# Reordered tile-1 transposes and one-hot builds, new PSUM banks for the final layer 1, and finer layer-2 and layer-3 waits in the hand-synchronised DLRM kernel

A Trainium2 kernel in raw Bass, reviewed for correctness before it was run.

## The reference

~~~python
import numpy as np
import jax
import jax.numpy as jnp
def _softmax(x, axis=-1):
    return jax.nn.softmax(x, axis=axis)
def _gelu(x):
    return jax.nn.gelu(x, approximate=True)
def _silu(x):
    return jax.nn.silu(x)
def _sigmoid(x):
    return jax.nn.sigmoid(x)
def _layernorm(x, axis=-1, eps=1e-05):
    m = jnp.mean(x, axis=axis, keepdims=True)
    v = jnp.var(x, axis=axis, keepdims=True)
    return (x - m) / jnp.sqrt(v + eps)
def _scatter_add(tgt, idx, src, axis=0):
    return tgt.at[idx].add(src)
def _segment_sum(src, seg, n):
    return jax.ops.segment_sum(src, seg, n)
kernel_name = 'mk_dlrm_tower_d1_rec_r8_8c864c'
def setup_inputs(seed: int=0):
    np.random.seed(seed)
    _w = jnp.asarray
    def _rec_inputs():
        import jax
        import jax.numpy as jnp
        _tk = jax.random.key(seed)
        dense_ctx = jax.random.normal(jax.random.fold_in(_tk, 190), (2048, 16), jnp.float32)
        ids = jnp.stack([jax.random.randint(jax.random.fold_in(_tk, 200 + f), (2048,), 0, v, jnp.int32) for f, v in enumerate([12500, 1000, 1250, 1000, 1000, 12500, 1000, 12500, 125000, 1000, 1250, 12500, 1250, 1250, 12500, 1000, 1250, 1250, 1250, 1000, 1000, 1000, 12500, 12500, 1250, 12500, 1250])], axis=1)
        tbl_0 = 0.05 * jax.random.normal(jax.random.fold_in(_tk, 500 + 0), (12500, 128), jnp.float32)
        tbl_1 = 0.05 * jax.random.normal(jax.random.fold_in(_tk, 500 + 1), (1000, 128), jnp.float32)
        tbl_2 = 0.05 * jax.random.normal(jax.random.fold_in(_tk, 500 + 2), (1250, 128), jnp.float32)
        tbl_3 = 0.05 * jax.random.normal(jax.random.fold_in(_tk, 500 + 3), (1000, 128), jnp.float32)
        tbl_4 = 0.05 * jax.random.normal(jax.random.fold_in(_tk, 500 + 4), (1000, 128), jnp.float32)
        tbl_5 = 0.05 * jax.random.normal(jax.random.fold_in(_tk, 500 + 5), (12500, 128), jnp.float32)
        tbl_6 = 0.05 * jax.random.normal(jax.random.fold_in(_tk, 500 + 6), (1000, 128), jnp.float32)
        tbl_7 = 0.05 * jax.random.normal(jax.random.fold_in(_tk, 500 + 7), (12500, 128), jnp.float32)
        tbl_8 = 0.05 * jax.random.normal(jax.random.fold_in(_tk, 500 + 8), (125000, 128), jnp.float32)
        tbl_9 = 0.05 * jax.random.normal(jax.random.fold_in(_tk, 500 + 9), (1000, 128), jnp.float32)
        tbl_10 = 0.05 * jax.random.normal(jax.random.fold_in(_tk, 500 + 10), (1250, 128), jnp.float32)
        tbl_11 = 0.05 * jax.random.normal(jax.random.fold_in(_tk, 500 + 11), (12500, 128), jnp.float32)
        tbl_12 = 0.05 * jax.random.normal(jax.random.fold_in(_tk, 500 + 12), (1250, 128), jnp.float32)
        tbl_13 = 0.05 * jax.random.normal(jax.random.fold_in(_tk, 500 + 13), (1250, 128), jnp.float32)
        tbl_14 = 0.05 * jax.random.normal(jax.random.fold_in(_tk, 500 + 14), (12500, 128), jnp.float32)
        tbl_15 = 0.05 * jax.random.normal(jax.random.fold_in(_tk, 500 + 15), (1000, 128), jnp.float32)
        tbl_16 = 0.05 * jax.random.normal(jax.random.fold_in(_tk, 500 + 16), (1250, 128), jnp.float32)
        tbl_17 = 0.05 * jax.random.normal(jax.random.fold_in(_tk, 500 + 17), (1250, 128), jnp.float32)
        tbl_18 = 0.05 * jax.random.normal(jax.random.fold_in(_tk, 500 + 18), (1250, 128), jnp.float32)
        tbl_19 = 0.05 * jax.random.normal(jax.random.fold_in(_tk, 500 + 19), (1000, 128), jnp.float32)
        tbl_20 = 0.05 * jax.random.normal(jax.random.fold_in(_tk, 500 + 20), (1000, 128), jnp.float32)
        tbl_21 = 0.05 * jax.random.normal(jax.random.fold_in(_tk, 500 + 21), (1000, 128), jnp.float32)
        tbl_22 = 0.05 * jax.random.normal(jax.random.fold_in(_tk, 500 + 22), (12500, 128), jnp.float32)
        tbl_23 = 0.05 * jax.random.normal(jax.random.fold_in(_tk, 500 + 23), (12500, 128), jnp.float32)
        tbl_24 = 0.05 * jax.random.normal(jax.random.fold_in(_tk, 500 + 24), (1250, 128), jnp.float32)
        tbl_25 = 0.05 * jax.random.normal(jax.random.fold_in(_tk, 500 + 25), (12500, 128), jnp.float32)
        tbl_26 = 0.05 * jax.random.normal(jax.random.fold_in(_tk, 500 + 26), (1250, 128), jnp.float32)
        _rk = jax.random.fold_in(_tk, 7)
        W_top1 = 0.0521996 * jax.random.normal(jax.random.fold_in(_tk, 801), (367, 512), jnp.float32)
        W_top2 = 0.0441942 * jax.random.normal(jax.random.fold_in(_tk, 802), (512, 256), jnp.float32)
        W_top3 = 0.0625 * jax.random.normal(jax.random.fold_in(_tk, 803), (256, 1), jnp.float32)
        b_top1 = jnp.zeros((512,), jnp.float32)
        b_top2 = jnp.zeros((256,), jnp.float32)
        return (dense_ctx, ids, tbl_0, tbl_1, tbl_2, tbl_3, tbl_4, tbl_5, tbl_6, tbl_7, tbl_8, tbl_9, tbl_10, tbl_11, tbl_12, tbl_13, tbl_14, tbl_15, tbl_16, tbl_17, tbl_18, tbl_19, tbl_20, tbl_21, tbl_22, tbl_23, tbl_24, tbl_25, tbl_26, W_top1, b_top1, W_top2, b_top2, W_top3)
    dense_ctx, ids, tbl_0, tbl_1, tbl_2, tbl_3, tbl_4, tbl_5, tbl_6, tbl_7, tbl_8, tbl_9, tbl_10, tbl_11, tbl_12, tbl_13, tbl_14, tbl_15, tbl_16, tbl_17, tbl_18, tbl_19, tbl_20, tbl_21, tbl_22, tbl_23, tbl_24, tbl_25, tbl_26, W_top1, b_top1, W_top2, b_top2, W_top3 = _rec_inputs()
    def _L0_rec_setup():
        import jax, jax.numpy as jnp
        import numpy as np
        def _tri_indices(num_feas):
            return np.array([i * num_feas + j for j in range(1, num_feas) for i in range(j)], dtype=np.int32)
        key = jax.random.key(seed)
        batch, num_feas, embed_dim = (2048, 27, 128)
        inputs = jax.random.normal(key, (batch, num_feas, embed_dim), dtype=jnp.float32)
        return {'inputs': inputs, 'num_feas': num_feas}
    _L0_rec_all = _L0_rec_setup()
    _L0_rec_in = {k: v for k, v in _L0_rec_all.items() if k in ()}
    del _L0_rec_all
    return {'dense_ctx': dense_ctx, 'ids': ids, 'tbl_0': tbl_0, 'tbl_1': tbl_1, 'tbl_2': tbl_2, 'tbl_3': tbl_3, 'tbl_4': tbl_4, 'tbl_5': tbl_5, 'tbl_6': tbl_6, 'tbl_7': tbl_7, 'tbl_8': tbl_8, 'tbl_9': tbl_9, 'tbl_10': tbl_10, 'tbl_11': tbl_11, 'tbl_12': tbl_12, 'tbl_13': tbl_13, 'tbl_14': tbl_14, 'tbl_15': tbl_15, 'tbl_16': tbl_16, 'tbl_17': tbl_17, 'tbl_18': tbl_18, 'tbl_19': tbl_19, 'tbl_20': tbl_20, 'tbl_21': tbl_21, 'tbl_22': tbl_22, 'tbl_23': tbl_23, 'tbl_24': tbl_24, 'tbl_25': tbl_25, 'tbl_26': tbl_26, 'W_top1': W_top1, 'b_top1': b_top1, 'W_top2': W_top2, 'b_top2': b_top2, 'W_top3': W_top3}
def reference(dense_ctx, ids, tbl_0, tbl_1, tbl_2, tbl_3, tbl_4, tbl_5, tbl_6, tbl_7, tbl_8, tbl_9, tbl_10, tbl_11, tbl_12, tbl_13, tbl_14, tbl_15, tbl_16, tbl_17, tbl_18, tbl_19, tbl_20, tbl_21, tbl_22, tbl_23, tbl_24, tbl_25, tbl_26, W_top1, b_top1, W_top2, b_top2, W_top3):
    import jax
    import jax.numpy as jnp
    def _L0_rec_ref(inputs, num_feas):
        import jax, jax.numpy as jnp
        import numpy as np
        def _tri_indices(num_feas):
            return np.array([i * num_feas + j for j in range(1, num_feas) for i in range(j)], dtype=np.int32)
        dot = jnp.einsum('bnd,bmd->bnm', inputs, inputs)
        idx = jnp.asarray(_tri_indices(num_feas))
        flat = dot.reshape(inputs.shape[0], num_feas * num_feas)
        return flat[:, idx]
    e = jnp.stack([tbl_0[ids[:, 0]], tbl_1[ids[:, 1]], tbl_2[ids[:, 2]], tbl_3[ids[:, 3]], tbl_4[ids[:, 4]], tbl_5[ids[:, 5]], tbl_6[ids[:, 6]], tbl_7[ids[:, 7]], tbl_8[ids[:, 8]], tbl_9[ids[:, 9]], tbl_10[ids[:, 10]], tbl_11[ids[:, 11]], tbl_12[ids[:, 12]], tbl_13[ids[:, 13]], tbl_14[ids[:, 14]], tbl_15[ids[:, 15]], tbl_16[ids[:, 16]], tbl_17[ids[:, 17]], tbl_18[ids[:, 18]], tbl_19[ids[:, 19]], tbl_20[ids[:, 20]], tbl_21[ids[:, 21]], tbl_22[ids[:, 22]], tbl_23[ids[:, 23]], tbl_24[ids[:, 24]], tbl_25[ids[:, 25]], tbl_26[ids[:, 26]]], axis=1)
    z = _L0_rec_ref(e, 27)
    z = z.reshape(z.shape[0], -1)
    h = jnp.concatenate([z, dense_ctx], axis=1)
    h = jnp.maximum(h @ W_top1 + b_top1, 0.0)
    h = jnp.maximum(h @ W_top2 + b_top2, 0.0)
    y = h @ W_top3
    return y
_drawn_inputs = setup_inputs
def setup_inputs(seed=0):
    import zlib
    import numpy as np
    out = dict(_drawn_inputs(seed))
    spreads = {'b_top1': (0.0, 0.1), 'b_top2': (0.0, 0.1)}
    factors = {}
    for name, (base, spread) in spreads.items():
        noise = np.random.default_rng([zlib.crc32(name.encode()), seed]).standard_normal(out[name].shape)
        drawn = base * np.exp(spread * noise) if base else spread * noise
        out[name] = jnp.asarray(drawn.astype(out[name].dtype))
    for name, factor in factors.items():
        out[name] = (out[name] * factor).astype(out[name].dtype)
    return out
~~~

## The kernel before

This version passed the check below.

~~~python
from contextlib import ExitStack
import concourse.bass as bass
from concourse import mybir
F32 = mybir.dt.float32
F16 = mybir.dt.float16
BF16 = mybir.dt.bfloat16
I32 = mybir.dt.int32
ALU = mybir.AluOpType
ACT = mybir.ActivationFunctionType
P = 128
BATCH = 2048
FEATS = 27
DIM = 128
DENSE = 16
HID1, HID2 = 512, 256
TILES = 2
COLS = TILES * P
PAIRS = BATCH // COLS
ONEHOT = [[3, 4], [9, 15], [19, 20]]
STEPS = len(ONEHOT)
TABLES = [range(2 * i, 2 * i + len(step)) for i, step in enumerate(ONEHOT)]
LAST_TABLES = [step[-1] for step in TABLES]
OH_FEATS = [f for step in ONEHOT for f in step]
OH_ROWS = 1000
CHUNKS = 8
OH_P = OH_ROWS // CHUNKS
PARTS = 3
GATHERED = [f for f in range(FEATS) if f not in OH_FEATS]
NG = len(GATHERED)
FPB = 4
BANKS = [GATHERED[k:k + FPB] for k in range(0, NG, FPB)]
NB = len(BANKS)
SPM, MPU = 4, 4
QUAD = 32
RUN = COLS // SPM
UNITS = P // SPM // MPU
I_ROWS = 28
M_DOT = (SPM - 1) * QUAD + I_ROWS
PJ = FEATS - 1
BLOCKS = [[26, 24, 14], [22, 20, 16, 6], [18, 12, 10, 8, 4, 2]]
FIRST = [0, 0, DENSE]
DENSE_CHUNK = len(FIRST) - 1
POOL_CHUNK = 1
KROWS = [first + sum(2 * r for r in chunk) for first, chunk in zip(FIRST, BLOCKS)]
Z_PLACES = [(r, c, FIRST[c] + sum(2 * x for x in chunk[:n]))
            for c, chunk in enumerate(BLOCKS) for n, r in enumerate(chunk)]
assert max(KROWS) <= P and sorted(r for r, _, _ in Z_PLACES) == list(range(2, FEATS, 2))
M1, M2 = HID1 // P, HID2 // P
USE_L1 = list(range(1, 1 + M1))
USE_L2 = list(range(1 + M1, 1 + M1 + M2))
USE_L3 = 1 + M1 + M2
MLP_USES = USE_L3 + 1
W1_LOADS = 2 * len(Z_PLACES) + 1
def runs(feats):
    out = []
    for i, f in enumerate(feats):
        if out and f == out[-1][1] + out[-1][2]:
            out[-1][2] += 1
        else:
            out.append([i, f, 1])
    return out
def mlp_before(n, use):
    return MLP_USES // 2 * n + use // 2
def turn_half(t, k):
    return (NB * t + k) % 2
def turns_before(j, t, k):
    return NB * j + (NB * t + k) // 2
def turns_of(j, t, half):
    return NB * j + (NB * (t + 1) - 1 - half) // 2 + 1
def dots_until(j, t):
    return TILES * (UNITS // 2) * j + UNITS // 2 * t
def wait_if(eng, sem, value):
    if isinstance(value, int) and value <= 0:
        return
    eng.wait_ge(sem, value)
def dlrm(nc, inp, z_dram, y_dram):
    with ExitStack() as ctx:
        def sb(name, shape, dt=F32):
            return ctx.enter_context(nc.sbuf_tensor(name, shape, dt))
        def bank(name):
            return ctx.enter_context(nc.psum_tensor(name, [P, 512], F32))
        def sem(name):
            return ctx.enter_context(nc.semaphore(name))
        ids = sb("ids", [P, TILES, FEATS], I32)
        ids_all = sb("ids_all", [P, PAIRS, TILES * FEATS], I32)
        ids16 = sb("ids16", [P, PAIRS, TILES * FEATS], F16)
        rows = [sb(f"rows{t}", [P, NG, DIM]) for t in range(TILES)]
        embT = sb("embT", [P, TILES, P, QUAD])
        raw = [sb(f"raw{x}", [P, CHUNKS, DIM]) for x in range(len(OH_FEATS))]
        rest = [sb(f"rest{i}", [P, CHUNKS, DIM]) for i in range(2)]
        table = [sb(f"table{x}", [P, CHUNKS, PARTS, DIM], BF16) for x in range(len(OH_FEATS))]
        row_ids = sb("row_ids", [P, CHUNKS], I32)
        row_idsf = sb("row_idsf", [P, CHUNKS])
        spread = [sb(f"spread{i}", [P, 2, COLS], F16) for i in range(STEPS)]
        onehot = [sb(f"onehot{x}", [P, CHUNKS, COLS], BF16) for x in range(len(OH_FEATS))]
        dots = sb("dots", [P, PJ, RUN])
        zT = sb("zT", [P, len(KROWS), COLS])
        z_lastT = sb("z_lastT", [P, len(KROWS), COLS])
        h1T = sb("h1T", [P, M1, COLS])
        h2T = sb("h2T", [P, M2, COLS])
        y = sb("y", [1, BATCH])
        ident = sb("ident", [P, P])
        ident16 = sb("ident16", [P, P], F16)
        dense = sb("dense", [P, TILES, DENSE])
        w1 = sb("w1", [P, len(KROWS), HID1])
        w2 = sb("w2", [P, M1, HID2])
        w3 = sb("w3", [P, M2])
        b1 = sb("b1", [P, M1])
        b2 = sb("b2", [P, M2])
        ps_turn = [bank(f"ps_turn{i}") for i in range(2)]
        ps_dot = [bank(f"ps_dot{i}") for i in range(2)]
        ps_mlp = [bank(f"ps_mlp{i}") for i in range(2)]
        ps_spread = bank("ps_spread")
        ps_pick = bank("ps_pick")
        ids_loaded = [sem(f"ids_loaded{t}") for t in range(TILES)]
        ids_all_loaded = sem("ids_all_loaded")
        ids16_ready = sem("ids16_ready")
        rows_free = sem("rows_free")
        gathered = [[sem(f"gathered{t}_{k}") for k in range(NB)] for t in range(TILES)]
        turned = [sem(f"turned{i}") for i in range(2)]
        turn_taken = [sem(f"turn_taken{i}") for i in range(2)]
        raw_loaded = [sem(f"raw_loaded{x}") for x in range(len(OH_FEATS))]
        high_ready = sem("high_ready")
        rest_ready = sem("rest_ready")
        mid_ready = sem("mid_ready")
        low_ready = sem("low_ready")
        spread_done = sem("spread_done")
        spread_taken = sem("spread_taken")
        onehot_ready = sem("onehot_ready")
        picked = sem("picked")
        pick_taken = sem("pick_taken")
        dotted = [sem(f"dotted{i}") for i in range(2)]
        dot_taken = [sem(f"dot_taken{i}") for i in range(2)]
        z_stored = sem("z_stored")
        z_loaded = sem("z_loaded")
        z_last_loaded = [sem(f"z_last_loaded{c}") for c in range(len(KROWS))]
        dense_loaded = sem("dense_loaded")
        dense_turned = sem("dense_turned")
        l1_done = sem("l1_done")
        l2_done = sem("l2_done")
        l3_done = sem("l3_done")
        mlp_taken = [sem(f"mlp_taken{i}") for i in range(2)]
        y_stored = sem("y_stored")
        ident_zero = sem("ident_zero")
        ident_ready = sem("ident_ready")
        ident16_ready = sem("ident16_ready")
        row_ids_made = sem("row_ids_made")
        row_ids_ready = sem("row_ids_ready")
        w1_zero = sem("w1_zero")
        tails_zero = sem("tails_zero")
        w1_loaded = sem("w1_loaded")
        w2_loaded = sem("w2_loaded")
        w3_loaded = sem("w3_loaded")
        bias_loaded = sem("bias_loaded")
        ids_v = inp["ids"].rearrange("(j p t) f -> j p t f", p=P, t=TILES)
        dense_v = inp["dense_ctx"].rearrange("(j p t) k -> j p t k", p=P, t=TILES)
        LAST_BANKS = [ps_mlp[USE_L1[0] % 2], ps_mlp[USE_L1[1] % 2], ps_turn[0], ps_turn[1]]
        def z_view(j):
            return z_dram[j].rearrange("(j i c) -> i j c", i=I_ROWS, c=COLS)
        def load_last(eng, chunks):
            for r, c, at in Z_PLACES:
                if c in chunks:
                    eng.dma_start(z_lastT[at:at + 2 * r, c, :], z_view(PAIRS - 1)[0:r, r - 2:r, :],
                                  ).then_inc(z_last_loaded[c], 16)
        block = ctx.enter_context(nc.Block())
        @block.gpsimd
        def _(pool):
            nc.gpsimd.memset(ident[:, :], 0.0).then_inc(ident_zero, 1)
            pool.wait_ge(ident_zero, 1)
            nc.gpsimd.affine_select(out=ident[:, :], in_=ident[:, :], compare_op=ALU.not_equal, fill=1.0,
                                    base=0, pattern=[[-1, P]], channel_multiplier=1).then_inc(ident_ready, 1)
            nc.gpsimd.iota(row_ids[:, :], pattern=[[1, CHUNKS]], base=0,
                           channel_multiplier=CHUNKS).then_inc(row_ids_made, 1)
            nc.gpsimd.memset(w1[:, :, :], 0.0).then_inc(w1_zero, 1)
            def gather_pair(j):
                for t in range(TILES):
                    pool.wait_ge(ids_loaded[t], 16 * (j + 1))
                    for k, feats in enumerate(BANKS):
                        if not isinstance(j, int):
                            pool.wait_ge(turned[turn_half(t, k)], turns_before(j - 1, t, k) + 1)
                            pool.sem_inc(rows_free, 1)
                        for f in feats:
                            nc.gpsimd.indirect_dma_start(
                                rows[t][:, GATHERED.index(f), :], None, inp[f"tbl_{f}"],
                                bass.IndirectOffsetOnAxis(ap=ids[:, t, f:f + 1], axis=0),
                            ).then_inc(gathered[t][k], 16)
            gather_pair(0)
            with pool.Fori(1, PAIRS) as j:
                gather_pair(j)
            pool.wait_ge(z_stored, 16 * SPM * (PAIRS - 1 + TILES))
            load_last(nc.gpsimd, [POOL_CHUNK])
        @block.sync
        def _(sp):
            def load_ids(j, t):
                sp.dma_start(ids[:, t, :], ids_v[j, :, t, :]).then_inc(ids_loaded[t], 16)
            def load_dense(j):
                wait_if(sp, dense_turned, j)
                sp.dma_start(dense[:, :, :], dense_v[j]).then_inc(dense_loaded, 16)
            def refill_ids(j):
                for t in range(TILES):
                    sp.wait_ge(turned[turn_half(t, NB - 1)], turns_before(j, t, NB - 1) + 1)
                    load_ids(j + 1, t)
            def bounce(j):
                for i in range(2):
                    sp.wait_ge(dot_taken[i], dots_until(j, TILES))
                z = z_view(j)
                for s in range(SPM):
                    sp.dma_start(z[:, :, s * RUN:(s + 1) * RUN],
                                 dots[s * QUAD:s * QUAD + I_ROWS, :, :]).then_inc(z_stored, 16)
                sp.wait_ge(z_stored, 16 * SPM * (j + 1))
                for r, c, at in Z_PLACES:
                    sp.dma_start(zT[at:at + 2 * r, c, :], z[0:r, r - 2:r, :]).then_inc(z_loaded, 16)
            def bounce_last():
                z = z_view(PAIRS - 1)
                for t in range(TILES):
                    for i in range(2):
                        sp.wait_ge(dot_taken[i], dots_until(PAIRS - 1, t + 1))
                    for s in range(SPM):
                        at = s * RUN + t * QUAD
                        sp.dma_start(z[:, :, at:at + QUAD], dots[s * QUAD:s * QUAD + I_ROWS, :, t * QUAD:(t + 1) * QUAD],
                                     ).then_inc(z_stored, 16)
                sp.wait_ge(z_stored, 16 * SPM * (PAIRS - 1 + TILES))
                load_last(nc.sync, [c for c in range(len(KROWS)) if c != POOL_CHUNK])
            for t in range(TILES):
                load_ids(0, t)
            sp.dma_start(ids_all[:, :, :], inp["ids"].rearrange("(j p t) f -> p j (t f)", p=P, t=TILES)).then_inc(ids_all_loaded, 16)
            for x, f in enumerate(OH_FEATS):
                sp.dma_start(raw[x][0:OH_P, :, :],
                             inp[f"tbl_{f}"].rearrange("(p c) d -> p c d", c=CHUNKS)).then_inc(raw_loaded[x], 16)
                if x == 3:
                    load_dense(0)
            sp.wait_ge(w1_zero, 1)
            for r, c, at in Z_PLACES:
                for j in (r - 1, r):
                    first = at + j - (r - 1)
                    sp.dma_start(w1[first:first + 2 * j - 1:2, c, :],
                                 inp["W_top1"][j * (j - 1) // 2:j * (j - 1) // 2 + j, :]).then_inc(w1_loaded, 16)
            sp.dma_start(w1[0:DENSE, DENSE_CHUNK, :], inp["W_top1"][FEATS * PJ // 2:, :]).then_inc(w1_loaded, 16)
            sp.dma_start(w2[:, :, :], inp["W_top2"].rearrange("(k p) n -> p k n", p=P)).then_inc(w2_loaded, 16)
            for m in range(M1):
                sp.dma_start(b1[:, m:m + 1], inp["b_top1"][m * P:(m + 1) * P].rearrange("(p o) -> p o", o=1)).then_inc(bias_loaded, 16)
            for m in range(M2):
                sp.dma_start(b2[:, m:m + 1], inp["b_top2"][m * P:(m + 1) * P].rearrange("(p o) -> p o", o=1)).then_inc(bias_loaded, 16)
                sp.dma_start(w3[:, m:m + 1], inp["W_top3"][m * P:(m + 1) * P, :]).then_inc(w3_loaded, 16)
            refill_ids(0)
            bounce(0)
            with sp.Fori(1, PAIRS - 1) as j:
                refill_ids(j)
                load_dense(j)
                bounce(j)
            load_dense(PAIRS - 1)
            bounce_last()
            sp.wait_ge(mlp_taken[USE_L3 % 2], mlp_before(PAIRS - 1, USE_L3) + 1)
            sp.dma_start(y_dram, y[:, :]).then_inc(y_stored, 16)
            sp.wait_ge(y_stored, 16)
        def high_bits(x):
            return x[0:OH_P, :, :].bitcast(BF16)[:, :, 1::2]
        def take_turned(eng, copy, j, t, k):
            half = turn_half(t, k)
            eng.wait_ge(turned[half], turns_before(j, t, k) + 1)
            for at, f, n in runs(BANKS[k]):
                last = copy(embT[:, t, :, f:f + n].rearrange("d p f -> d f p"),
                            ps_turn[half][:, at * P:(at + n) * P].rearrange("d (f p) -> d f p", f=n))
            last.then_inc(turn_taken[half], 1)
        def take_dots(eng, copy, j, t, u):
            half = u % 2
            if t == 0 and u < 2:
                wait_if(eng, z_stored, 16 * SPM * j)
            eng.wait_ge(dotted[half], dots_until(j, t) + u // 2 + 1)
            src = ps_dot[half][:, :].rearrange("p (q c) -> p q c", q=MPU)
            for s in range(SPM):
                at = slice(s * QUAD, s * QUAD + I_ROWS)
                first = t * QUAD + u * MPU
                last = copy(dots[at, :, first:first + MPU].rearrange("p j q -> p q j"), src[at, :, s * PJ:(s + 1) * PJ])
            last.then_inc(dot_taken[half], 1)
        @block.scalar
        def _(act):
            def take_spread(j, step):
                act.wait_ge(spread_done, STEPS * j + step + 1)
                n = len(ONEHOT[step])
                nc.scalar.copy(spread[step][:, 0:n, :],
                               ps_spread[:, 0:n * COLS].rearrange("p (x c) -> p x c", x=n)).then_inc(spread_taken, 1)
            def take_picked(j, step):
                act.wait_ge(picked, STEPS * j + step + 1)
                feats = ONEHOT[step]
                n = len(feats)
                by = feats[-1] - feats[0] if n > 1 else 1
                for t in range(TILES):
                    last = nc.scalar.copy(
                        embT[:, t, :, feats[0]:feats[-1] + 1:by].rearrange("d p f -> d f p"),
                        ps_pick[:, 0:n * COLS].rearrange("d (f t p) -> d t f p", f=n, t=TILES)[:, t, :, :])
                last.then_inc(pick_taken, 1)
            def layer1(n, m, src=None):
                half = USE_L1[m] % 2
                act.wait_ge(l1_done, M1 * n + m + 1)
                nc.scalar.activation(h1T[:, m, :], (src or ps_mlp[half])[:, 0:COLS], ACT.Relu,
                                     bias=b1[:, m:m + 1]).then_inc(mlp_taken[half], 1)
            def layer2(n, m):
                half = USE_L2[m] % 2
                act.wait_ge(l2_done, M2 * n + m + 1)
                nc.scalar.activation(h2T[:, m, :], ps_mlp[half][:, 0:COLS], ACT.Relu,
                                     bias=b2[:, m:m + 1]).then_inc(mlp_taken[half], 1)
            def turned_bank(j, t, k):
                take_turned(act, nc.scalar.copy, j, t, k)
            def dots_unit(j, t, u):
                take_dots(act, nc.scalar.copy, j, t, u)
            def high_part(x):
                act.wait_ge(raw_loaded[x], 16)
                nc.scalar.copy(table[x][0:OH_P, :, 0, :], high_bits(raw[x])).then_inc(high_ready, 1)
            def mid_part(x):
                act.wait_ge(rest_ready, x + 1)
                nc.scalar.copy(table[x][0:OH_P, :, 1, :], high_bits(rest[x % 2])).then_inc(mid_ready, 1)
            def second_half(j, mlp, ahead):
                if ahead:
                    take_spread(j + 1, 0)
                dots_unit(j, 0, 0)
                for k in range(0, NB, 2):
                    dots_unit(j, 0, k + 2)
                    if mlp and k == 2:
                        layer1(j - 1, 0)
                    turned_bank(j, 1, k)
                if mlp:
                    layer1(j - 1, 1)
                dots_unit(j, 1, 0)
                if mlp and ahead:
                    layer1(j - 1, 2)
                dots_unit(j, 1, 2)
                if mlp and ahead:
                    layer1(j - 1, 3)
                if ahead:
                    take_spread(j + 1, 1)
                dots_unit(j, 1, 4)
                if mlp and ahead:
                    layer2(j - 1, 0)
                    layer2(j - 1, 1)
                dots_unit(j, 1, 6)
            def pair(j):
                act.wait_ge(dotted[1], dots_until(j, 0))
                take_picked(j, 0)
                turned_bank(j, 0, 0)
                take_spread(j, 2)
                take_picked(j, 1)
                turned_bank(j, 0, 2)
                turned_bank(j, 0, 4)
                take_picked(j, 2)
            take_spread(0, 0)
            high_part(0)
            mid_part(0)
            take_spread(0, 1)
            take_spread(0, 2)
            for x in (1, 2):
                high_part(x)
                mid_part(x)
            turned_bank(0, 0, 0)
            for x in range(1, NB):
                if x + 2 < len(OH_FEATS):
                    high_part(x + 2)
                if x in LAST_TABLES:
                    take_picked(0, LAST_TABLES.index(x))
                if x + 2 < len(OH_FEATS):
                    mid_part(x + 2)
                turned_bank(0, 0, x)
            act.wait_ge(bias_loaded, 16 * (M1 + M2))
            second_half(0, False, True)
            with act.Fori(1, PAIRS - 1) as j:
                pair(j)
                second_half(j, True, True)
            pair(PAIRS - 1)
            second_half(PAIRS - 1, True, False)
            for m in range(2, M1):
                layer1(PAIRS - 2, m)
            for m in range(M2):
                layer2(PAIRS - 2, m)
            for m in range(M1):
                layer1(PAIRS - 1, m, LAST_BANKS[m])
            for m in range(M2):
                layer2(PAIRS - 1, m)
        @block.vector
        def _(dve):
            nc.vector.memset(embT[:, :, :, FEATS:], 0.0).then_inc(tails_zero, 1)
            dve.wait_ge(ident_ready, 1)
            nc.vector.tensor_copy(ident16[:, :], ident[:, :]).then_inc(ident16_ready, 1)
            dve.wait_ge(row_ids_made, 1)
            nc.vector.tensor_copy(row_idsf[:, :], row_ids[:, :]).then_inc(row_ids_ready, 1)
            dve.wait_ge(ids_all_loaded, 16)
            nc.vector.tensor_copy(ids16[:, :, :], ids_all[:, :, :]).then_inc(ids16_ready, 1)
            dve.wait_ge(row_ids_ready, 1)
            def one_onehot(j, x):
                step, i = divmod(x, 2)
                dve.wait_ge(spread_taken, STEPS * j + step + 1)
                for c in range(CHUNKS):
                    last = nc.vector.tensor_scalar(onehot[x][0:OH_P, c, :], spread[step][0:OH_P, i, :],
                                                   row_idsf[0:OH_P, c:c + 1], None, ALU.is_equal)
                last.then_inc(onehot_ready, 1)
            def make_onehot(j, step):
                for x in TABLES[step]:
                    one_onehot(j, x)
            def take_dense(n, out=zT):
                dve.wait_ge(dense_turned, n + 1)
                nc.vector.tensor_copy(out[0:DENSE, DENSE_CHUNK, :].rearrange("k (s t q) -> k t q s", s=SPM, t=TILES),
                                      ps_mlp[0][0:DENSE, 0:COLS].rearrange("k (t q s) -> k t q s", t=TILES, s=SPM),
                                      ).then_inc(mlp_taken[0], 1)
            def take_y(n):
                dve.wait_ge(l3_done, n + 1)
                nc.vector.tensor_copy(y[:, bass.ds(n * COLS, COLS)].rearrange("o (q s t) -> o s t q", s=SPM, t=TILES),
                                      ps_mlp[1][0:1, 0:COLS].rearrange("o (s t q) -> o s t q", s=SPM, t=TILES),
                                      ).then_inc(mlp_taken[1], 1)
            def turned_bank(j, t, k):
                take_turned(dve, nc.vector.tensor_copy, j, t, k)
            def dots_unit(j, t, u):
                take_dots(dve, nc.vector.tensor_copy, j, t, u)
            def take_rest(x):
                dve.wait_ge(raw_loaded[x], 16)
                if x >= 2:
                    dve.wait_ge(mid_ready, x - 1)
                nc.vector.tensor_tensor(rest[x % 2][0:OH_P, :, :], raw[x][0:OH_P, :, :], high_bits(raw[x]),
                                        ALU.subtract).then_inc(rest_ready, 1)
            def low_part(x):
                dve.wait_ge(rest_ready, x + 1)
                nc.vector.tensor_tensor(table[x][0:OH_P, :, 2, :], rest[x % 2][0:OH_P, :, :],
                                        high_bits(rest[x % 2]), ALU.subtract).then_inc(low_ready, 1)
            def second_half(j, mlp, ahead):
                dots_unit(j, 0, 1)
                if ahead:
                    one_onehot(j + 1, 0)
                for k in range(1, NB, 2):
                    dots_unit(j, 0, k + 2)
                    turned_bank(j, 1, k)
                    if ahead and k == 1:
                        one_onehot(j + 1, 1)
                for u in range(1, UNITS, 2):
                    dots_unit(j, 1, u)
                if ahead:
                    make_onehot(j + 1, 1)
                if mlp and ahead:
                    take_y(j - 1)
            def pair(j):
                turned_bank(j, 0, 1)
                make_onehot(j, 2)
                turned_bank(j, 0, 3)
                turned_bank(j, 0, 5)
                take_dense(j - 1)
            for x in range(len(OH_FEATS)):
                take_rest(x)
                one_onehot(0, x)
                low_part(x)
            second_half(0, False, True)
            with dve.Fori(1, PAIRS - 1) as j:
                pair(j)
                second_half(j, True, True)
            pair(PAIRS - 1)
            second_half(PAIRS - 1, False, False)
            take_y(PAIRS - 2)
            take_dense(PAIRS - 1, z_lastT)
            take_y(PAIRS - 1)
        @block.tensor
        def _(pe):
            def spread_ids(j, step):
                wait_if(pe, spread_taken, STEPS * j + step)
                for i, f in enumerate(ONEHOT[step]):
                    for t in range(TILES):
                        at = (i * TILES + t) * P
                        one = ids16[:, bass.ds(j, 1), t * FEATS + f].to_broadcast([P, P])
                        last = nc.tensor.matmul(ps_spread[:, at:at + P], one, ident16[:, :], start=True, stop=True)
                last.then_inc(spread_done, 1)
            def pick(j, x):
                step, i = divmod(x, 2)
                if i == 0:
                    wait_if(pe, pick_taken, STEPS * j + step)
                pe.wait_ge(onehot_ready, len(OH_FEATS) * j + x + 1)
                if isinstance(j, int):
                    for part_ready in (high_ready, mid_ready, low_ready):
                        pe.wait_ge(part_ready, x + 1)
                for c in range(CHUNKS):
                    for part in range(PARTS):
                        last = nc.tensor.matmul(ps_pick[:, i * COLS:(i + 1) * COLS], table[x][0:OH_P, c, part, :],
                                                onehot[x][0:OH_P, c, :], start=(c == 0 and part == 0),
                                                stop=(c == CHUNKS - 1 and part == PARTS - 1))
                if x == TABLES[step][-1]:
                    last.then_inc(picked, 1)
            def turn(j, t, k):
                half = turn_half(t, k)
                pe.wait_ge(gathered[t][k], 16 * len(BANKS[k]) * (j + 1))
                wait_if(pe, turn_taken[half], turns_before(j, t, k))
                for i, f in enumerate(BANKS[k]):
                    last = nc.tensor.transpose(ps_turn[half][:, i * P:(i + 1) * P],
                                               rows[t][:, GATHERED.index(f), :], ident[:, :])
                last.then_inc(turned[half], 1)
            def dot(j, t, u):
                if u == 0:
                    for half in range(2):
                        pe.wait_ge(turn_taken[half], turns_of(j, t, half))
                    pe.wait_ge(pick_taken, STEPS * (j + 1))
                wait_if(pe, dot_taken[u % 2], dots_until(j, t) + u // 2)
                for m in range(MPU):
                    q = u * MPU + m
                    left = embT[:, t, q * SPM:(q + 1) * SPM, :].rearrange("d s f -> d (s f)")[:, 0:M_DOT]
                    right = embT[:, t, q * SPM:(q + 1) * SPM, 1:FEATS]
                    last = nc.tensor.matmul(ps_dot[u % 2][0:M_DOT, m * P:m * P + SPM * PJ], left, right, start=True, stop=True)
                last.then_inc(dotted[u % 2], 1)
            def turn_dense(n):
                pe.wait_ge(dense_loaded, 16 * (n + 1))
                for t in range(TILES):
                    last = nc.tensor.transpose(ps_mlp[0][0:DENSE, t * P:(t + 1) * P], dense[:, t, :], ident[:, :])
                last.then_inc(dense_turned, 1)
            def layer1(n, m):
                half = USE_L1[m] % 2
                if m == 0:
                    pe.wait_ge(z_loaded, 16 * len(Z_PLACES) * (n + 1))
                    pe.wait_ge(mlp_taken[0], mlp_before(n, 0) + 1)
                else:
                    pe.wait_ge(mlp_taken[half], mlp_before(n, USE_L1[m]))
                for c, k in enumerate(KROWS):
                    last = nc.tensor.matmul(ps_mlp[half][:, 0:COLS], w1[0:k, c, m * P:(m + 1) * P], zT[0:k, c, :],
                                            start=(c == 0), stop=(c == len(KROWS) - 1))
                last.then_inc(l1_done, 1)
            def layer1_last():
                pe.wait_ge(mlp_taken[0], mlp_before(PAIRS - 1, 0) + 1)
                for c, k in enumerate(KROWS):
                    pe.wait_ge(z_last_loaded[c], 16 * len(BLOCKS[c]))
                    for m in range(M1):
                        last = nc.tensor.matmul(LAST_BANKS[m][:, 0:COLS], w1[0:k, c, m * P:(m + 1) * P],
                                                z_lastT[0:k, c, :], start=(c == 0), stop=(c == len(KROWS) - 1))
                        if c == len(KROWS) - 1:
                            last.then_inc(l1_done, 1)
            def layer2(n, m):
                half = USE_L2[m] % 2
                if m == 0:
                    for use in USE_L1[-2:]:
                        pe.wait_ge(mlp_taken[use % 2], mlp_before(n, use) + 1)
                for c in range(M1):
                    last = nc.tensor.matmul(ps_mlp[half][:, 0:COLS], w2[:, c, m * P:(m + 1) * P], h1T[:, c, :],
                                            start=(c == 0), stop=(c == M1 - 1))
                last.then_inc(l2_done, 1)
            def layer3(n):
                for use in USE_L2:
                    pe.wait_ge(mlp_taken[use % 2], mlp_before(n, use) + 1)
                for c in range(M2):
                    last = nc.tensor.matmul(ps_mlp[USE_L3 % 2][0:1, 0:COLS], w3[:, c:c + 1], h2T[:, c, :],
                                            start=(c == 0), stop=(c == M2 - 1))
                last.then_inc(l3_done, 1)
            def second_half(j, mlp, ahead):
                if ahead:
                    spread_ids(j + 1, 0)
                dot(j, 0, 0)
                dot(j, 0, 1)
                for k in range(NB):
                    dot(j, 0, k + 2)
                    if mlp and k == 2:
                        layer1(j - 1, 0)
                    if ahead and k in (3, 4):
                        pick(j + 1, k - 3)
                    turn(j, 1, k)
                if mlp:
                    layer1(j - 1, 1)
                dot(j, 1, 0)
                dot(j, 1, 1)
                if mlp and ahead:
                    layer1(j - 1, 2)
                dot(j, 1, 2)
                if mlp and ahead:
                    layer1(j - 1, 3)
                dot(j, 1, 3)
                if ahead:
                    spread_ids(j + 1, 1)
                dot(j, 1, 4)
                if mlp and ahead:
                    layer2(j - 1, 0)
                dot(j, 1, 5)
                if mlp and ahead:
                    layer2(j - 1, 1)
                dot(j, 1, 6)
                dot(j, 1, 7)
                if mlp and ahead:
                    layer3(j - 1)
            def pair(j):
                turn(j, 0, 0)
                turn(j, 0, 1)
                spread_ids(j, 2)
                pick(j, 2)
                pick(j, 3)
                turn(j, 0, 2)
                turn(j, 0, 3)
                pick(j, 4)
                turn(j, 0, 4)
                turn(j, 0, 5)
                turn_dense(j - 1)
                pick(j, 5)
            pe.wait_ge(ident_ready, 1)
            pe.wait_ge(ident16_ready, 1)
            pe.wait_ge(ids16_ready, 1)
            for step in range(STEPS):
                spread_ids(0, step)
            for x in range(NB):
                if x < len(OH_FEATS):
                    pick(0, x)
                turn(0, 0, x)
            pe.wait_ge(tails_zero, 1)
            second_half(0, False, True)
            pe.wait_ge(w1_loaded, 16 * W1_LOADS)
            pe.wait_ge(w2_loaded, 16)
            pe.wait_ge(w3_loaded, 16 * M2)
            with pe.Fori(1, PAIRS - 1) as j:
                pair(j)
                second_half(j, True, True)
            pair(PAIRS - 1)
            second_half(PAIRS - 1, True, False)
            for m in range(2, M1):
                layer1(PAIRS - 2, m)
            for m in range(M2):
                layer2(PAIRS - 2, m)
            layer3(PAIRS - 2)
            turn_dense(PAIRS - 1)
            layer1_last()
            for m in range(M2):
                layer2(PAIRS - 1, m)
            layer3(PAIRS - 1)
_INS = ["dense_ctx", "ids"] + [f"tbl_{f}" for f in range(FEATS)] + ["W_top1", "b_top1", "W_top2", "b_top2", "W_top3"]
def kernel(**inputs):
    import numpy as _np
    import concourse.bacc as _bacc
    from concourse import mybir as _mybir
    from concourse.bass_utils import run_bass_kernel_spmd as _run
    nc = _bacc.Bacc("TRN2", target_bir_lowering=False, num_devices=1)
    arrays, aps = {}, {}
    for name in _INS:
        a = _np.ascontiguousarray(inputs[name])
        arrays[f"in_{name}_dram"] = a
        aps[name] = nc.dram_tensor(f"in_{name}_dram", a.shape, _mybir.dt.from_np(a.dtype), kind="ExternalInput").ap()
    z = nc.dram_tensor("z_dram", (PAIRS, PJ * I_ROWS * COLS), _mybir.dt.float32).ap()
    y = nc.dram_tensor("out_0_dram", (BATCH, 1), _mybir.dt.float32, kind="ExternalOutput").ap()
    dlrm(nc, aps, z, y.rearrange("b o -> o b"))
    r = _run(nc, [arrays], core_ids=[0])
    return r.results[0]["out_0_dram"]
~~~

## The change

The change shortens stalls on the tensor engine. The first transpose of each pair's second tile now runs ahead of the first tile's dot products, and one one-hot build moves ahead of the last dot evacuation. In the tail, layer 1 of the last pair accumulates in the two transpose banks plus the spread and pick banks, so its first K-chunk can start before layer 3 of the previous pair has finished. Layers 2 and 3 wait for the activation chunks between their matmuls, instead of for all of them up front: layer 3 waits for each chunk just before the matmul that reads it, and layer 2 waits for chunks 0 and 2 at c=0, chunk 1 at c=1 and chunk 3 at c=3.

~~~diff
--- before.py
+++ after.py
@@ -153,9 +153,9 @@
         w3_loaded = sem("w3_loaded")
         bias_loaded = sem("bias_loaded")
         ids_v = inp["ids"].rearrange("(j p t) f -> j p t f", p=P, t=TILES)
         dense_v = inp["dense_ctx"].rearrange("(j p t) k -> j p t k", p=P, t=TILES)
-        LAST_BANKS = [ps_mlp[USE_L1[0] % 2], ps_mlp[USE_L1[1] % 2], ps_turn[0], ps_turn[1]]
+        LAST_BANKS = [*ps_turn, ps_spread, ps_pick]
         def z_view(j):
             return z_dram[j].rearrange("(j i c) -> i j c", i=I_ROWS, c=COLS)
         def load_last(eng, chunks):
             for r, c, at in Z_PLACES:
@@ -312,10 +312,12 @@
                 nc.scalar.copy(table[x][0:OH_P, :, 1, :], high_bits(rest[x % 2])).then_inc(mid_ready, 1)
             def second_half(j, mlp, ahead):
                 if ahead:
                     take_spread(j + 1, 0)
+                turned_bank(j, 1, 0)
                 dots_unit(j, 0, 0)
-                for k in range(0, NB, 2):
+                dots_unit(j, 0, 2)
+                for k in range(2, NB, 2):
                     dots_unit(j, 0, k + 2)
                     if mlp and k == 2:
                         layer1(j - 1, 0)
                     turned_bank(j, 1, k)
@@ -428,11 +430,13 @@
                     turned_bank(j, 1, k)
                     if ahead and k == 1:
                         one_onehot(j + 1, 1)
                 for u in range(1, UNITS, 2):
+                    if ahead and u == UNITS - 1:
+                        one_onehot(j + 1, 2)
                     dots_unit(j, 1, u)
                 if ahead:
-                    make_onehot(j + 1, 1)
+                    one_onehot(j + 1, 3)
                 if mlp and ahead:
                     take_y(j - 1)
             def pair(j):
                 turned_bank(j, 0, 1)
@@ -513,39 +517,41 @@
                 for c, k in enumerate(KROWS):
                     last = nc.tensor.matmul(ps_mlp[half][:, 0:COLS], w1[0:k, c, m * P:(m + 1) * P], zT[0:k, c, :],
                                             start=(c == 0), stop=(c == len(KROWS) - 1))
                 last.then_inc(l1_done, 1)
-            def layer1_last():
-                pe.wait_ge(mlp_taken[0], mlp_before(PAIRS - 1, 0) + 1)
-                for c, k in enumerate(KROWS):
-                    pe.wait_ge(z_last_loaded[c], 16 * len(BLOCKS[c]))
-                    for m in range(M1):
-                        last = nc.tensor.matmul(LAST_BANKS[m][:, 0:COLS], w1[0:k, c, m * P:(m + 1) * P],
-                                                z_lastT[0:k, c, :], start=(c == 0), stop=(c == len(KROWS) - 1))
-                        if c == len(KROWS) - 1:
-                            last.then_inc(l1_done, 1)
+            def layer1_last(c):
+                pe.wait_ge(z_last_loaded[c], 16 * len(BLOCKS[c]))
+                if c == DENSE_CHUNK:
+                    pe.wait_ge(mlp_taken[0], mlp_before(PAIRS - 1, 0) + 1)
+                k = KROWS[c]
+                for m in range(M1):
+                    last = nc.tensor.matmul(LAST_BANKS[m][:, 0:COLS], w1[0:k, c, m * P:(m + 1) * P],
+                                            z_lastT[0:k, c, :], start=(c == 0), stop=(c == len(KROWS) - 1))
+                    if c == len(KROWS) - 1:
+                        last.then_inc(l1_done, 1)
             def layer2(n, m):
                 half = USE_L2[m] % 2
-                if m == 0:
-                    for use in USE_L1[-2:]:
+                for c in range(M1):
+                    if m == 0 and c != 2:
+                        use = USE_L1[max(c, 2) if c != 1 else 1]
                         pe.wait_ge(mlp_taken[use % 2], mlp_before(n, use) + 1)
-                for c in range(M1):
                     last = nc.tensor.matmul(ps_mlp[half][:, 0:COLS], w2[:, c, m * P:(m + 1) * P], h1T[:, c, :],
                                             start=(c == 0), stop=(c == M1 - 1))
                 last.then_inc(l2_done, 1)
             def layer3(n):
-                for use in USE_L2:
-                    pe.wait_ge(mlp_taken[use % 2], mlp_before(n, use) + 1)
                 for c in range(M2):
+                    pe.wait_ge(mlp_taken[USE_L2[c] % 2], mlp_before(n, USE_L2[c]) + 1)
                     last = nc.tensor.matmul(ps_mlp[USE_L3 % 2][0:1, 0:COLS], w3[:, c:c + 1], h2T[:, c, :],
                                             start=(c == 0), stop=(c == M2 - 1))
                 last.then_inc(l3_done, 1)
             def second_half(j, mlp, ahead):
                 if ahead:
                     spread_ids(j + 1, 0)
+                turn(j, 1, 0)
                 dot(j, 0, 0)
                 dot(j, 0, 1)
-                for k in range(NB):
+                dot(j, 0, 2)
+                for k in range(1, NB):
                     dot(j, 0, k + 2)
                     if mlp and k == 2:
                         layer1(j - 1, 0)
                     if ahead and k in (3, 4):
@@ -608,11 +614,13 @@
             for m in range(2, M1):
                 layer1(PAIRS - 2, m)
             for m in range(M2):
                 layer2(PAIRS - 2, m)
+            layer1_last(0)
             layer3(PAIRS - 2)
             turn_dense(PAIRS - 1)
-            layer1_last()
+            for c in range(1, len(KROWS)):
+                layer1_last(c)
             for m in range(M2):
                 layer2(PAIRS - 1, m)
             layer3(PAIRS - 1)
 _INS = ["dense_ctx", "ids"] + [f"tbl_{f}" for f in range(FEATS)] + ["W_top1", "b_top1", "W_top2", "b_top2", "W_top3"]
~~~

## The check

The check is the build for the chip, then a run in the instruction-level simulator with its race detector on. The run must end, and the outputs must be finite and agree with the reference within bounds. The ways it can end:

A. it passes
B. a data race: two accesses to the same memory (SBUF, PSUM or DRAM) that nothing orders, a PSUM bank conflict among them
C. a semaphore race: a wait that different increments can meet, or an increment or clear that is not ordered with a wait and can change what the wait sees
D. deadlock or hang: instructions wait on each other for ever, whether the build finds the cycle, the simulator stops, or the run times out
E. NaN or inf turns up in an output or on the way
F. wrong values: finite, but they differ from the reference by more than the check allows
G. a read of memory that was never written or still holds another tile's data, or an access out of bounds
H. the build refuses the kernel: no space, an operand or instruction that the hardware rules do not allow, or a check of the builder such as low-precision accumulation
I. the chip stops the program with an error

## The review, before the run

**New `LAST_BANKS = [*ps_turn, ps_spread, ps_pick]`.** This is the riskiest part, because `layer1_last(0)` has no explicit bank-free wait. Each bank's last reader must be ordered before it.
- `ps_turn`: `dot(7,1,0)` waits for `turn_taken[half]` >= `turns_of(7,1,half)` = 48, which covers every evacuation.
- `ps_pick`: `dot(7,0,0)` waits for `pick_taken` >= 24, the last `take_picked(7,2)`.
- `ps_spread`: the last reader is `take_spread(7,2)`, which raises `spread_taken` to 24. `one_onehot(7,4)` waits for 24, and `pick(7,4)` waits for that one-hot. ScalarE also runs this copy before `take_picked(7,2)`. With `ahead` false, no later spread is issued.

Each of the four accumulation groups owns a whole bank. Between the chunks only `layer3(6)` (`ps_mlp[1]`) and `turn_dense(7)` (`ps_mlp[0]`) write, so no `start` clears an open group.

**`layer1_last(c)` data.** Chunk 0 waits for 48 on `z_last_loaded[0]`, from three DMAs. Chunk 1 has four DMAs and chunk 2 has six. The dense rows are only in chunk 2, where `mlp_taken[0]` >= 29 is awaited; layers up to pair 6 give 28 and `take_dense(7)` gives 29. `l1_done` is raised only on chunk 2, which follows `take_dense(7)`. VectorE runs that after `take_y(6)`, so ScalarE's increments of `mlp_taken[1]` to 29 and 30 cannot overtake 28.

**Tail deadlock.** PE blocks in `layer1_last(0)` on SP's loads. Those need only the pair-7 dot evacuations, which VectorE and ScalarE finish before `take_y(6)` and `layer1(7,·)`. There is no cycle.

**`layer2` waits.** The index expression gives use 3 at c=0, use 2 at c=1 and use 4 at c=3.
- c=0: `mlp_taken[1]` >= 4n+2 covers h1T chunks 0 and 2 and frees `ps_mlp[1]`, the output bank of m=0.
- c=1: `mlp_taken[0]` >= 4n+2 covers chunk 1.
- c=3: `mlp_taken[0]` >= 4n+3 covers chunk 3 and frees `ps_mlp[0]` for m=1.

For n=7 the values are 30, 30 and 31, all reached.

**`layer3` waits.** c=0 needs `mlp_taken[1]` >= 4n+3, which covers h2T chunk 0 and its own output bank. c=1 needs `mlp_taken[0]` >= 4n+4. `turn_dense` still follows that second wait, so `ps_mlp[0]` is free. The final store's wait for 32 is met.

**Early `turn(j,1,0)`.** It waits for `turn_taken[0]` >= 6j+3, supplied by ScalarE's `turned_bank(j,0,4)`, which precedes it. Its gather needs ids refilled after pair j-1's turns, so nothing waits on pair j's dots. ScalarE makes the matching move, taking the bank before `dots_unit(j,0,0)`. The units are still each visited once: 0, 2, 4, 6 on ScalarE and 1, 3, 5, 7 on VectorE. The order of turns per half is unchanged, so Pool's and SP's `turned` thresholds hold.

**embT tile 1 reuse.** `turned_bank(j,1,0)` now writes before any pair-j dot is awaited. `act.wait_ge(dotted[1], dots_until(j, 0))` in `pair(j)` requires 8j, the last dot of pair j-1. The PE turn is also queued behind those dots.

**Early `one_onehot(j+1,2)`.** It needs `spread_taken` >= 3(j+1)+2. PE issues `spread_ids(j+1,1)` before `dot(j,1,4)`, and ScalarE takes it before `dots_unit(j,1,4)`, so neither needs dot unit 7. The old reader of `onehot[2]`, `pick(j,2)`, precedes `dot(j,1,5)`, which VectorE has already awaited. One-hots are still made in order 0 to 5, so the `onehot_ready` counts match.

**Numerics and build.** Shapes, dtypes and accumulation order are unchanged, and eight PSUM banks are used as before.

The place that deserves the least trust is the reuse of `ps_spread`, which is ordered only transitively. The chain does close.

Chances: A 93%, B 3%, C 1%, D 1%, E 0.3%, F 0.7%, G 0.4%, H 0.5%, I 0.1%.

Forecast: A.

## The result

The version passed the check.

## Which parts matter

Each of these was run through the same check:

- the change without its part at lines 157 to 157 (from `LAST_BANKS = [ps_mlp[USE_L1[0] % 2], ps_mlp[USE_L1[1] % 2], ps_turn[0]`) of the kernel before: failed with a data race ("PsumBankConflict: PSUM bank conflict (core 0): PE WRITE(ps_mlp1) and the earlier Activation READ(ps_mlp1) both use PSUM bank 5, partitions 0-31, and nothing orders them: the earlier instruction is Activation instruction #450 and engine PE is only synchronized with Activation instructions through #449. Two engines may not access one 2048-byte PSUM bank within the same 32-partition quadrant at the same time, reads included and whether or not their bytes overlap (here partitions 0-127 on Activation and 0-127 on PE): the bank is one single-ported RAM per par")
- the change without its part at lines 536 to 539 (from `for use in USE_L2:`) of the kernel before: passed the check

## Why

**The bank list and the early first chunk go together.** The tail now runs `layer1_last(0)` straight after `layer2(PAIRS - 2, m)` and before `layer3(PAIRS - 2)`. The old list began with `ps_mlp[1]` and `ps_mlp[0]`. One shown run kept that list with the rest of the change, and it failed: "PE WRITE(ps_mlp1) and the earlier Activation READ(ps_mlp1)" with nothing ordering them.

Code order identifies the read. The pair-6 `layer2` for m=0 writes `ps_mlp[1]` (use 5), and ScalarE evacuates it. PE's wait for that evacuation is use 5 in `layer3(6)`, which now comes later than the chunk-0 matmuls. The previous ScalarE read of that bank, use 3, was already covered at c=0 of `layer2`. The use-5 read is therefore the only ScalarE read of that bank left open.

Ordering alone would not have saved the old list. `layer3(6)` starts a group in `ps_mlp[1]` and `turn_dense(7)` transposes into `ps_mlp[0]`, both while the layer-1 groups would still be open there. The skill page "PSUM — Partial Sum Buffer" says such a start clears the other group's written bits in the quadrants it writes. That outcome was not run; the conflict was reported first.

**Why the new banks are free.** All four are finished by waits PE has already passed.
- `ps_turn`: `dot(7,1,0)` waits for `turn_taken` of both halves at `turns_of` = 48.
- `ps_pick`: `dot(7,0,0)` waits for `pe.wait_ge(pick_taken, STEPS * (j + 1))`, which is 24.
- `ps_spread`: `take_spread(7,2)` raises `spread_taken` to 24. `one_onehot(7,4)` waits for 24, and `pick(7,4)` waits for that one-hot. With `ahead` false, no later spread is written.

**layer1_last.** Each chunk waits for its own DMAs: 48, 64 and 96 on three semaphores. The wait for `take_dense` (29 on `mlp_taken[0]`) sits at chunk 2, which holds the dense rows. `l1_done` also rises only there, so ScalarE's pair-7 increments of `mlp_taken[1]` follow `take_y(6)`.

**layer2's waits.** c=0 waits for use 3, not use 1, through `max(c, 2)`. This covers chunks 0 and 2 and also frees `ps_mlp[1]`, the bank m=0 writes. In the tail's pair 6, where no dot waits come in between, waiting only for use 1 would let PE write that bank while ScalarE could still be reading use 3 (not run).

**layer3's waits.** The run that kept the old up-front waits passed. That part is not needed for correctness, and the finer form is safe in the full version.

**The early turn.** PE issues `turn(j, 1, 0)` before `dot(j, 0, 0)`, and ScalarE takes it before `dots_unit(j, 0, 0)`. Moving only ScalarE would deadlock (not run). PE's old order is dots 0, 1, 2, then the turn, and dot 2 waits for ScalarE's unit 0. ScalarE would be waiting for the turn before taking unit 0.

**The early one-hot.** `one_onehot(j + 1, 2)` runs before unit 7. Its spread is issued before `dot(j,1,4)` and taken before `dots_unit(j,1,4)`. `pick(j,2)`, the old reader of the buffer, precedes the `dot(j,1,5)` that VectorE has already awaited.

**Not settled.** No run isolates the early turn, the early one-hot, the `layer2` waits or the split of `layer1_last`. Their safety rests on the full pass and the counting above. No timing is shown.

## On a chip

No chip run is shown, and the pass says nothing of speed. The skill page "PSUM — Partial Sum Buffer" says that two engines meeting in one bank and quadrant raise `PSUM_COLLISION` and corrupt data; by the counting above the code's waits close those meetings, but no chip run has tested it.

## The review in hindsight

The forecast of A was right. The deciding step was to find, for each bank in the new `LAST_BANKS`, the wait that PE had already passed: `turns_of(7,1,half)` = 48, `pick_taken` at 24, and the `spread_taken` chain through `one_onehot(7,4)` and `pick(7,4)`. It ranked the bank change as the riskiest part, and the run with the old list failed in exactly that area.

The review also noted that only `layer3(6)` and `turn_dense(7)` write between the chunks, both in `ps_mlp` banks. It stopped short of saying that this, together with ScalarE's still-unawaited read of `ps_mlp[1]`, makes the new list a requirement of the early chunk. This is an omission rather than an error.

Its counts for `layer2` and `layer3` agree with the code, and the run with the old `layer3` waits fits its account.

## What to carry to other kernels

When an accumulation is moved ahead of other work, list every wait it used to stand behind and check which of them was freeing its output bank. The run with the old bank list failed because the wait that released `ps_mlp[1]` now came after the first write. Check too what else starts a group in the same bank while the moved one is open. A bank may be freed by a wait made for another purpose, so follow the chain to the last reader with real counts.
